# A change to a kernel

A Trainium2 kernel in raw Bass. Each change is traced through the code before it is run; then its result is given, and at the end why.

## The inputs

From the reference program:

~~~python
kernel_name = 'mk_adaln_attn_ffn_d1_seqx_r8_28af5c'
~~~

The reference program's inputs, by name, type and shape:

~~~text
x: float32 [16, 128, 128]
cond_1024: float32 [16, 128]
L0_cond_gate_w: float32 [384, 4]
L0_cond_gate_b: float32 [4]
L0_cond_time_w: float32 [128, 8]
L0_cond_time_b: float32 [8]
L0_cond_ew1: float32 [4, 128, 512]
L0_cond_eb1: float32 [4, 512]
L0_cond_ew2: float32 [4, 512, 128]
L0_cond_eb2: float32 [4, 128]
L0_cond_sw1: float32 [128, 512]
L0_cond_sb1: float32 [512]
L0_cond_sw2: float32 [512, 128]
L0_cond_sb2: float32 [128]
L0_attn_in_proj_w: float32 [772, 128]
L0_attn_conv_w: float32 [512, 4]
L0_attn_conv_b: float32 [512]
L0_attn_dt_bias: float32 [4]
L0_attn_A_log: float32 [4]
L0_attn_D: float32 [4]
L0_attn_norm_w: float32 [256]
L0_attn_out_proj_w: float32 [128, 256]
L0_cond2_weight_matrix: float32 [256, 128]
L0_cond2_W_proj: float32 [128, 128]
L0_cond2_b_proj: float32 [128]
L0_ffn_w1: float32 [512, 128]
L0_ffn_b1: float32 [512]
L0_ffn_w2: float32 [128, 512]
L0_ffn_b2: float32 [128]
~~~

## The kernel

This version passes the check below. Parts that the changes do not touch are left out, as marked.

~~~python
import concourse.bass as bass
from concourse import mybir
from contextlib import ExitStack
class Order:
    def __init__(self, eng, sem):
        self.eng, self.sem, self.count, self.turn, self.per = eng, sem, 0, None, 0
    def step(self, ins):
        self.count += 1
        ins.then_inc(self.sem, 1)
        return self.count
    def wait(self, mark=None):
        mark = self.count if mark is None else mark
        self.eng.wait_ge(self.sem, mark if self.turn is None else self.turn * self.per + mark)
    def link(self, ins):
        self.step(ins)
        self.wait()
    def enter(self, turn, per):
        self.turn, self.per, self.first = turn, per, self.count
    def leave(self, turns):
        assert self.count - self.first == self.per, (self.count - self.first, self.per)
        self.turn, self.count = None, self.first + turns * self.per
class Stage:
    def __init__(self, eng, sem, per):
        self.eng, self.sem, self.per, self.base, self.n = eng, sem, per, None, per
    def group(self, g):
        assert self.n == self.per, (self.n, self.per)
        self.base, self.n = g * self.per, 0
    def resume(self, g):
        self.base = g * self.per
    def step(self, ins):
        self.n += 1
        ins.then_inc(self.sem, 1)
        return self.n
    def wait(self, mark=None):
        self.eng.wait_ge(self.sem, self.base + (self.n if mark is None else mark))
    def link(self, ins):
        self.step(ins)
        self.wait()
def build(nc, x, cond, gate_w, gate_b, time_w, time_b, ew1, eb1, ew2, eb2, sw1, sb1, sw2, sb2,
# ... lines 40 to 44 left out
    ALU = mybir.AluOpType
    ACT = mybir.ActivationFunctionType
    AX = mybir.AxisListType
    P = 128
    B, L, DM = x.shape
    E = gate_w.shape[1]
    H = sw1.shape[1]
    HC = H // P
    DI = out_w.shape[1]
    JI = DI // P
    NH = dt_bias.shape[0]
    HD = DI // NH
    CD = conv_w.shape[0]
    JC = CD // P
    KW = conv_w.shape[1]
    F = f_w1.shape[0]
    FC = F // P
    GB = 4
    NG = B // GB
    GT = GB * L
    L3 = L // 3
    EPS = 1e-5
    MAGIC = 1.5 * 2.0 ** 23
    K = 2
    U = GB * K
    XS, WS, CS, IS = 8.0, 1024.0, 8.0, 64.0
    ctx = ExitStack()
    with ctx:
        def sb(name, shape, dt=f32):
            return ctx.enter_context(nc.sbuf_tensor(name, shape, dt))
        def sem(name):
            return ctx.enter_context(nc.semaphore(name))
        bank = [ctx.enter_context(nc.psum_tensor(f"bank{i}", [P, 512], f32)) for i in range(8)]
# ... lines 78 to 80 left out
        c_hi = sb("c_hi", [P, B * L], f16)
        c_lo = sb("c_lo", [P, B * L], f16)
# ... lines 83 to 93 left out
        C_SB1, C_CB, C_PB, C_NW, C_COND, C_END = 0, 4, 8, 9, 11, 27
# ... lines 95 to 100 left out
        TAP0 = DI + NH
        in_hi = sb("in_hi", [P, TAP0 + KW * CD], f16)
        in_lo = sb("in_lo", [P, TAP0 + KW * CD], f16)
# ... lines 104 to 167 left out
        xbc = sb("xbc", [P, JC, GT])
# ... lines 169 to 197 left out
        q1 = sb("q1", [P, GT], bf16)
        q1_T = sb("q1_T", [P, GT], bf16)
        h_pre = ffn_work[:, 0, :].rearrange("p (b f) -> p b f", f=F)
        h_act = ffn_work[:, 1, :].rearrange("p (b f) -> p b f", f=F)
# ... lines 202 to 205 left out
        names = """proj_in thirds_ready bias_in down_s_in downs_in ident_ready
# ... lines 207 to 212 left out
            c_T_psum c_hi_ready c_lo_ready res_ready dt_psum
            in_psum in_hi_ready in_ready out_psum out_ready in_tap_ready u_psum u_ready uw_psum uw_ready eb_psum eb_ready
            abs_done sum_psum wmean_ready w_q_ready w_qT_psum w_qT_ready
            dt_in dt_exp dt_w dt_ln dt_mul
            z_psum z_ready xbc_psum xbc_ready xD_ready res_b2_ready out_proj_psum v_b v_last v_c dA_ready xs_T_psum x_dt_ready g_psum bc_psum
            scan_done mix_ready y_psum y_g_ready y_sq_ready m_psum ss_psum ms_ready yr_ready
            r_grp_ready rT_psum rT_ready e_psum e_ready dA_grp_ready
# ... lines 220 to 222 left out
        x_in = [sem(f"x_in{g}") for g in range(NG)]
        X_BANK = (7, 4, 5, 3)
        ROWS = 5
        def col(c, n=1):
            return cols[:, c:c + n]
        def in_part(k):
            return slice(0, TAP0) if k is None else bass.ds(TAP0 + k * CD, CD)
        def ffn_bank(g, b):
            return bank[b % 2] if last(g) else bank[5 + b % 2]
        def q1_bank(g):
            return bank[4] if last(g) else bank[0] if isinstance(g, int) else bank[7]
        def last(g):
            return isinstance(g, int) and g == NG - 1
        def grp(t, g):
            return t[:, bass.ds(g * GB, GB), :].rearrange("p b d -> p (b d)")
        block = ctx.enter_context(nc.Block())
        @block.sync
        def _(sp):
            for g in range(NG):
# ... lines 242 to 248 left out
            sp.dma_start(down[:, 0:E * H].rearrange("p (c d) -> p c d", d=DM),
                         ew2.rearrange("e (c p) d -> p (e c) d", p=P)).then_inc(s["downs_in"], 16)
            for dst, src in ((eb1_rows[:, :], eb1), (b2_rows[0:E, :], eb2),
                             (b2_rows[E:E + 1, :], sb2.rearrange("(c p) -> c p", p=P))):
                sp.dma_start(dst, src).then_inc(s["bias_in"], 16)
            for dst, src in ((in_nat[:, :, :], in_w[0:6 * P, :].rearrange("(c p) d -> p c d", p=P)),
                             (in_nat_dt[:, :], in_w[6 * P:6 * P + NH, :]),
                             (conv_w_sb[:, :, :], conv_w.rearrange("(c p) k -> p c k", p=P)),
# ... lines 257 to 259 left out
                             (out_nat[:, :], out_w)):
                sp.dma_start(dst, src).then_inc(s["in_in"], 16)
            for dst, src in ((w1_nat[:, :, :], f_w1.rearrange("(c p) d -> p c d", p=P)), (w2_nat[:, :], f_w2),
                             (b1_sb[:, :], f_b1.partition_broadcast(P)), (b2_sb[:, :], f_b2.partition_broadcast(P))):
                sp.dma_start(dst, src).then_inc(s["ffn_in"], 16)
            sp.sem_inc(s["out_sent"], 16)
            with sp.Fori(0, NG) as g:
# ... lines 267 to 271 left out
        def _(pool):
# ... lines 273 to 277 left out
            for dst, src in ((gate_w_sb[:, :, :], gate_w.rearrange("(j p) e -> p j e", p=P)),
                             (gate_b_sb[:, :], gate_b.partition_broadcast(B)),
                             (time_w_sb[:, :], time_w),
                             (time_b_sb[:, :], time_b.partition_broadcast(B))):
                pool.dma_start(dst, src).then_inc(s["gate_in"], 16)
            pool.dma_start(mix_sb[:, :, :], mix_w.rearrange("(k p) c -> p k c", p=P)).then_inc(s["mix_in"], 16)
            order.step(pool.memset(mask[:, :], 1.0))
# ... lines 285 to 310 left out
            def bias_weights(g):
                pool.tensor_tensor(w_mask_T[:, :, :], w_T[:, bass.ds(g * GB, GB)].unsqueeze(2).broadcast_to([E + 1, GB, L]),
                                   mask_T[:, :].unsqueeze(1).broadcast_to([E + 1, GB, L]), ALU.mult)\
                    .then_inc(s["w_mask_T_ready"], 1)
            def residual(g):
                pool.wait_ge(s["y_added"], (g + 2) * GB)
                pool.tensor_tensor(grp(res, g), c_grp[:, :, :].rearrange("p b d -> p (b d)"), grp(x_tok, g), ALU.add)\
                    .then_inc(s["res_ready"], 1)
            def times_tap(k):
                pool.tensor_tensor(in_tap[:, :, :], in_nat[:, JI:, :],
                                   conv_w_sb[:, :, bass.ds(k, 1)].broadcast_to([P, JC, DM]), ALU.mult)\
                    .then_inc(s["in_tap_ready"], 1)
# ... lines 323 to 341 left out
            def times_D(g):
                pool.wait_ge(s["xbc_ready"], g * JC + JI)
                pool.wait_ge(s["y_g_ready"], (g + 1) * JI)
                pool.tensor_tensor(xD[:, :, :], xbc[:, 0:JI, :], D_col[:, :].unsqueeze(2).broadcast_to([P, JI, GT]),
                                   ALU.mult).then_inc(s["xD_ready"], 1)
            def norm_power(g):
                pool.wait_ge(s["ms_ready"], g + 1)
                pool.tensor_tensor(y_r[:, :], y_ms[:, :], minus_half[:, :], ALU.pow).then_inc(s["yr_ready"], 1)
            def add_b2(g):
                pool.wait_ge(s["r_grp_ready"], (g + 1) * GB)
                pool.tensor_tensor(res[:, bass.ds(g * GB, GB), :], r_grp[:, :, :],
                                   b2_sb[:, :].unsqueeze(1).broadcast_to([P, GB, DM]), ALU.add)\
                    .then_inc(s["res_b2_ready"], 1)
            def quant_power(g, k):
                pool.wait_ge(s[f"ms{k + 1}"], g + 1)
                pool.tensor_tensor(rr[:, k, :], ms[:, k, :], minus_half[:, :], ALU.pow)\
                    .then_inc(s[f"rr{k + 1}"], 1)
            def pool_turn(i, ssm=True, ffn=True):
                if ffn:
                    quant_power(i - 1, 0)
                if ssm:
                    times_D(i)
                    norm_power(i)
                if ffn:
                    quant_power(i - 1, 1)
                if ssm:
                    add_b2(i)
# ... lines 369 to 381 left out
        def _(act):
            small = ((cond, C_COND), (sb1.rearrange("(c p) -> c p", p=P), C_SB1),
                     (conv_b.rearrange("(c p) -> c p", p=P), C_CB), (proj_b.rearrange("(c p) -> c p", p=P), C_PB),
                     (norm_w.rearrange("(c p) -> c p", p=P), C_NW))
            for src, c in small:
                act.dma_start(rows[c:c + src.shape[0], :], src).then_inc(s["rows_in"], 16)
            assert len(small) == ROWS
            for g in range(NG):
# ... lines 390 to 392 left out
                act.wait_ge(s["thirds_ready"], g + 1)
                act.activation(x_hi[:, g * GT:(g + 1) * GT], bank[X_BANK[g]][:, :], ACT.Copy, scale=XS)\
                    .then_inc(s["x_hi_ready"], 1)
            act.wait_ge(s["cols_ready"], 1)
            act.activation(cond_silu[:, :], col(C_COND, B), ACT.Silu).then_inc(s["silu_ready"], 1)
            act.wait_ge(s["gl_ready"], 1)
            act.activation(prob[:, :], gl[:, :], ACT.Exp, bias=gmax[:, 0:1], accum_out=gsum[:, 0:1])\
                .then_inc(s["prob_exp"], 1)
            act.wait_ge(s["u_psum"], 1)
            act.activation(u_T[:, :], bank[7][:, 0:B], ACT.Gelu, bias=col(C_PB)).then_inc(s["u_ready"], 1)
            act.wait_ge(s["experts_in"], 16)
            for e in range(E):
                act.activation(up_hi[:, e * H:(e + 1) * H], up_nat[:, e, :], ACT.Copy, scale=WS)\
                    .then_inc(s["up_hi_ready"], 1)
            act.sem_inc(s["gelu_done"], 2)
            act.sem_inc(s["y_s_copied"], 1)
            def shared_gelu(g, c):
                act.wait_ge(s["up_s_done"], g * HC + c + 1)
                act.activation(hid_s[:, c, :], bank[c % 3][:, :], ACT.Gelu_apprx_tanh, bias=col(C_SB1 + c),
                               scale=1.0 / (XS * WS)).then_inc(s["gelu_s_done"], 1)
            def slot_gelu(g, u):
                act.wait_ge(s["pre_done"], g * U + u + 1)
                act.wait_ge(s["down_done"], g * U + u + 1)
                act.activation(hid[:, u % 4, :], pre[:, u % 2, :], ACT.Gelu_apprx_tanh).then_inc(s["gelu_done"], 1)
            def copy_shared(g, first):
                act.wait_ge(s["down_s_done"], g + 1)
                if not first:
                    act.wait_ge(s["c_T_psum"], g)
                    act.wait_ge(s["res_ready"], g)
                act.copy(c_grp[:, :, :].rearrange("p b d -> p (b d)"), bank[3][:, :]).then_inc(s["y_s_copied"], 1)
            def first_parts(g):
                act.wait_ge(s["c_T_psum"], g + 1)
                act.activation(c_hi[:, bass.ds(g * GT, GT)], bank[6][:, :], ACT.Copy, scale=CS)\
                    .then_inc(s["c_hi_ready"], 1)
            def in_first(k, n):
                act.wait_ge(s["in_psum"], n)
                at = in_part(k)
                act.activation(in_hi[:, at], bank[7][:, 0:TAP0 if k is None else CD], ACT.Copy, scale=IS)\
                    .then_inc(s["in_hi_ready"], 1)
            def act_group(g, more):
                for u in range(2, U):
                    slot_gelu(g, u)
                if more:
                    act.wait_ge(s["down_s_done"], g + 1)
                    for c in range(HC):
                        shared_gelu(g + 1, c)
                    slot_gelu(g + 1, 0)
                    slot_gelu(g + 1, 1)
                in_first(g, g + 2)
                first_parts(g)
                if more:
                    copy_shared(g + 1, False)
            for c in range(HC):
                shared_gelu(0, c)
            slot_gelu(0, 0)
            slot_gelu(0, 1)
            in_first(None, 1)
            act.wait_ge(s["ffn_in"], 64)
            act.activation(wabs[:, 0, :], w1_nat[:, :, :].rearrange("p c d -> p (c d)"), ACT.Abs,
                           accum_out=wsum[:, 0:1]).then_inc(s["abs_done"], 1)
            act.activation(wabs[:, 1, :], w2_nat[:, :], ACT.Abs, accum_out=wsum[:, 1:2]).then_inc(s["abs_done"], 1)
            copy_shared(0, True)
            with act.Fori(0, NG - 1) as g:
                act_group(g, True)
            act_group(NG - 1, False)
            act.sem_inc(s["e_ready"], 1)
            act.sem_inc(s["z_ready"], JI)
            for k, dst in enumerate((w1_qT[:, :], w2_qT[:, :, :].rearrange("p c d -> p (c d)"))):
                act.wait_ge(s["w_qT_psum"], k + 1)
                act.copy(dst, bank[6 - k][:, 0:256].bitcast(bf16)).then_inc(s["w_qT_ready"], 1)
            act.activation(A_pos[:, :], A_sb[:, :], ACT.Exp).then_inc(s["dt_exp"], 1)
            act.wait_ge(s["dt_in"], 1)
            act.activation(dt_t[1][:, :], dt_t[0][:, :], ACT.Exp, scale=-1.0).then_inc(s["dt_exp"], 1)
            act.wait_ge(s["dt_w"], 1)
            act.activation(dt_t[3][:, :], dt_t[2][:, :], ACT.Ln).then_inc(s["dt_ln"], 1)
            act.wait_ge(s["dt_mul"], 1)
            act.activation(dA_all[:, :, :].rearrange("p b h -> p (b h)"), dt_t[0][:, :], ACT.Exp, scale=-1.0)\
                .then_inc(s["dt_exp"], 1)
            def silu_x(g, j):
                act.wait_ge(s["xbc_psum"], g * JC + j + 1)
                if j < JI:
                    act.wait_ge(s["xs_T_psum"], (g + 1) * 2)
                    act.wait_ge(s["xD_ready"], g + 1)
                else:
                    act.wait_ge(s["g_psum"], g + 1)
                act.activation(xbc[:, j, :], bank[j % 2][:, :], ACT.Silu, bias=col(C_CB + j),
                               scale=1.0 / (CS * IS)).then_inc(s["xbc_ready"], 1)
            def silu_z(g, j):
                act.wait_ge(s["z_psum"], g * JI + j + 1)
                act.wait_ge(s["y_g_ready"], (g + 1) * JI)
                act.activation(z_act[:, j, :], bank[j][:, :], ACT.Silu, scale=1.0 / (CS * IS)).then_inc(s["z_ready"], 1)
            def squares(g):
                for j in range(JI):
                    act.wait_ge(s["y_g_ready"], (g + 1) * JI + j + 1)
                    act.activation(y_sq[:, j, :], y_g[:, j, :], ACT.Square).then_inc(s["y_sq_ready"], 1)
            def copy_r_T(g):
                act.wait_ge(s["rT_psum"], g + 1)
                act.copy(r_T[:, :], bank[2][:, :]).then_inc(s["rT_ready"], 1)
            def copy_e(g):
                act.wait_ge(s["e_psum"], g + 1)
                act.copy(grp(e_all, g), bank[3][:, :]).then_inc(s["e_ready"], 1)
            def squares_1(g):
                for b in range(GB):
                    act.activation(sq_scr[:, b, 0:DM], e_all[:, bass.ds(g * GB + b, 1), :].rearrange("p b d -> p (b d)"),
                                   ACT.Square, accum_out=ssq[:, 0, b:b + 1]).then_inc(s["ssq1"], 1)
            def copy_q1_T(g):
                act.wait_ge(s["q1T_psum"], g + 1)
                act.copy(q1_T[:, :], q1_bank(g)[:, 0:GT // 2].bitcast(bf16)).then_inc(s["q1T_ready"], 1)
            def gelu(g, b):
                act.wait_ge(s["h_pre_ready"], g * GB + b + 1)
                act.activation(h_act[:, b, :], h_pre[:, b, :], ACT.Gelu).then_inc(s["h_act_ready"], 1)
            def squares_2(g, b):
                act.wait_ge(s["h_act_ready"], g * GB + b + 1)
                act.activation(sq_scr[:, b, :], h_act[:, b, :], ACT.Square,
                               accum_out=ssq[:, 1, b:b + 1]).then_inc(s["ssq2"], 1)
            def copy_q2_T(g, b):
                act.wait_ge(s["q2T_psum"], g * GB + b + 1)
                act.copy(q2_T[:, b, :], ffn_bank(g, b)[:, 0:F // 2].bitcast(bf16)).then_inc(s["q2T_ready"], 1)
            def act_turn(i, proj=True, ssm=True, ffn=True):
                if proj:
                    silu_x(i + 1, 0)
# ... lines 514 to 573 left out
        def _(dve):
            order = Order(dve, s["v_order"])
            v, link = nc.vector, order.link
            def exact_parts(whole, rest, parts, n):
                for k in range(3):
                    link(v.tensor_copy(parts[0:n, k, :], whole))
                    if k < 2:
                        link(v.tensor_tensor(rest[0:n, k, :], whole, parts[0:n, k, :], ALU.subtract))
                        whole = rest[0:n, k, :]
            def x_second(g):
                dve.wait_ge(s["x_hi_ready"], g + 1)
                at = slice(g * GT, (g + 1) * GT)
                v.scalar_tensor_tensor(out=x_lo[:, at], in0=bank[X_BANK[g]][:, :], scalar=XS, in1=x_hi[:, at],
                                       op0=ALU.mult, op1=ALU.subtract).then_inc(s["x_lo_ready"], 1)
            def up_second(e, n):
                dve.wait_ge(s["up_hi_ready"], n)
                v.scalar_tensor_tensor(out=up_lo[:, e * H:(e + 1) * H], in0=up_nat[:, e, :], scalar=WS,
                                       in1=up_hi[:, e * H:(e + 1) * H], op0=ALU.mult, op1=ALU.subtract)\
                    .then_inc(s["up_lo_ready"], 1)
# ... lines 593 to 675 left out
            def slot_pre(g, u):
                dve.wait_ge(s["up_done"], g * U + u + 1)
                dve.wait_ge(s["gelu_done"], g * U + u + 1)
                bias = slot_bias[:, :, :, :].rearrange("p b k c -> p (b k) c")[:, bass.ds(g * U + u, 1), :]
                v.scalar_tensor_tensor(out=pre[:, u % 2, :].rearrange("p (c t) -> p c t", t=L),
                                       in0=bank[(u + 1) % 3][:, :].rearrange("p (c t) -> p c t", t=L),
                                       scalar=1.0 / (XS * WS),
                                       in1=bias.rearrange("p o c -> p (o c)").unsqueeze(2).broadcast_to([P, HC, L]),
                                       op0=ALU.mult, op1=ALU.add).then_inc(s["pre_done"], 1)
            def add_slots(g):
                dve.wait_ge(s["y_s_copied"], g + 2)
                for k in range(K):
                    dve.wait_ge(s["down_done"], 4 + (g + 1) * U - K + k + 1)
                    for b in range(GB):
                        if k:
                            dve.wait_ge(s["v_order"], v0 + g * GB + b + 1)
                        w = w_slot[:, bass.ds(g * GB + b, 1), k]
                        ins = v.scalar_tensor_tensor(out=c_grp[:, b, :], in0=bank[4 + k][:, b * DM:(b + 1) * DM],
                                                     scalar=w, in1=c_grp[:, b, :], op0=ALU.mult, op1=ALU.add)
                        ins.then_inc(s["y_added"] if k else s["v_order"], 1)
            def second_parts(g):
                dve.wait_ge(s["c_hi_ready"], g + 1)
                v.scalar_tensor_tensor(out=c_lo[:, bass.ds(g * GT, GT)], in0=bank[6][:, :], scalar=CS,
                                       in1=c_hi[:, bass.ds(g * GT, GT)], op0=ALU.mult, op1=ALU.subtract)\
                    .then_inc(s["c_lo_ready"], 1)
            def in_second(k, n):
                dve.wait_ge(s["in_hi_ready"], n)
                at = in_part(k)
                v.scalar_tensor_tensor(out=in_lo[:, at], in0=bank[7][:, 0:TAP0 if k is None else CD], scalar=IS,
                                       in1=in_hi[:, at], op0=ALU.mult, op1=ALU.subtract).then_inc(s["in_ready"], 1)
            def vector_group(g, more):
                for u in range(2, U):
                    slot_pre(g, u)
                add_slots(g)
                if more:
                    slot_pre(g + 1, 0)
                    slot_pre(g + 1, 1)
                in_second(g, g + 2)
                second_parts(g)
            for g in range(1, NG):
                x_second(g)
            slot_pre(0, 0)
            slot_pre(0, 1)
            in_second(None, 1)
            dve.wait_ge(s["out_psum"], 1)
            for j in range(JI):
                order.step(v.tensor_scalar(out_T[:, j, :], bank[6][:, j * P:(j + 1) * P], col(C_NW + j), None, ALU.mult))
            for h in range(NH):
                lo = h % 2 * HD
                order.step(v.tensor_copy(D_col[lo:lo + HD, h // 2:h // 2 + 1], D_all[lo:lo + HD, h:h + 1]))
            order.wait()
            dve.sem_inc(s["out_ready"], 1)
            dve.wait_ge(s["sum_psum"], 1)
            link(v.tensor_scalar(wmean[:, :], bank[7][:, 0:2], 1.0 / (F * DM), 1e-5, ALU.mult, ALU.max))
            link(v.reciprocal(wscale[:, :], wmean[:, :]))
            dve.sem_inc(s["wmean_ready"], 1)
            exact_parts(uw[:, :], uw_rest, uw_parts, B)
            v0 = order.count
            with dve.Fori(0, NG - 1) as g:
                vector_group(g, True)
            vector_group(NG - 1, False)
            order.count += NG * GB
            dve.wait_ge(s["dt_psum"], 1)
# ... lines 739 to 766 left out
            def x_times_dt(g):
                for m in range(2):
                    dve.wait_ge(s["xs_T_psum"], g * 2 + 2 + m + 1)
                    dtb = dt_all[:, bass.ds(g * GB + 2 * m, 2), :].rearrange("p b h -> p (b h)")
                    v.tensor_tensor(x_dt[:, 2 * m:2 * m + 2, :].rearrange("p b (h q) -> p (b h) q", q=HD),
                                    bank[2 + m][:, :].rearrange("p (m q) -> p m q", q=HD),
                                    dtb.unsqueeze(2).broadcast_to([P, 2 * NH, HD]),
                                    ALU.mult).then_inc(s["x_dt_ready"], 1)
            def scan(g, b):
                dve.wait_ge(s["bc_psum"], g * GB + b + 1)
                if b >= 2:
                    dve.wait_ge(s["mix_ready"], g * GB + b - 1)
                v.tensor_tensor_scan(out=decay[:, b % 2, :], data0=bank[5 + b % 2][:, :],
                                     data1=ident4[:, :, :].rearrange("p h t -> p (h t)"), initial=0.0,
                                     op0=ALU.mult, op1=ALU.add).then_inc(s["scan_done"], 1)
            def mix(g, b):
                dve.wait_ge(s["scan_done"], g * GB + b + 1)
                if b == 0:
                    dve.wait_ge(s["g_psum"], g + 2)
                if b >= 2:
                    dve.wait_ge(s["y_psum"], g * GB + b - 1)
                v.tensor_tensor(mixer[:, b % 2, :].rearrange("p (h t) -> p h t", t=L),
                                decay[:, b % 2, :].rearrange("p (h t) -> p h t", t=L),
                                bank[4][:, b * L:(b + 1) * L].unsqueeze(1).broadcast_to([P, NH, L]),
                                ALU.mult).then_inc(s["mix_ready"], 1)
            def gate_y(g):
                own_b.group(g)
                dve.wait_ge(s["z_ready"], (g + 2) * JI)
                dve.wait_ge(s["xD_ready"], g + 2)
                dve.wait_ge(s["y_psum"], (g + 1) * GB)
                for j in range(JI):
                    own_b.step(v.tensor_tensor(y_g[:, j, :], bank[2 + j][:, :], xD[:, j, :], ALU.add))
                for j in range(JI):
                    own_b.wait(j + 1)
                    v.tensor_tensor(y_g[:, j, :], y_g[:, j, :], z_act[:, j, :], ALU.mult)\
                        .then_inc(s["y_g_ready"], 1)
            def mean_square(g):
                dve.wait_ge(s["ss_psum"], g + 1)
                v.tensor_scalar(y_ms[:, :], bank[7][:, 0:GB], 1.0 / DI, EPS, ALU.mult, ALU.add)\
                    .then_inc(s["ms_ready"], 1)
            def add_residual(g):
                dve.wait_ge(s["out_proj_psum"], g + 1)
                dve.wait_ge(s["yr_ready"], g + 1)
                dve.wait_ge(s["res_b2_ready"], g + 1)
                for b in range(GB):
                    v.scalar_tensor_tensor(out=r_grp[:, b, :], in0=bank[4][:, b * DM:(b + 1) * DM],
                                           scalar=y_r[:, b:b + 1],
                                           in1=res[:, bass.ds(g * GB + b, 1), :].rearrange("p b d -> p (b d)"),
                                           op0=ALU.mult, op1=ALU.add).then_inc(s["r_grp_ready"], 1)
            def own_of(g):
                return own_last if last(g) else own_c
            def largest_1(g):
                own_of(g).group(0 if last(g) else g)
                dve.wait_ge(s["e_ready"], g + 2)
                own_of(g).step(v.tensor_reduce(amax[:, 0, :], e_all[:, bass.ds(g * GB, GB), :], AX.X, ALU.max,
                                           apply_absolute_value=True))
            def mean_squares(g, k):
                dve.wait_ge(s[f"ssq{k + 1}"], (g + 1) * GB)
                v.tensor_scalar(ms[:, k, :], ssq[:, k, :], 1.0 / (DM, F)[k], EPS, ALU.mult, ALU.add)\
                    .then_inc(s[f"ms{k + 1}"], 1)
            def scales(g, k):
                if k == 1:
                    dve.wait_ge(s["y_out_ready"], g + 1)
                dve.wait_ge(s[f"rr{k + 1}"], g + 1)
                own_of(g).wait()
                link = own_of(g).link
                link(v.tensor_tensor(cl[:, k, :], amax[:, k, :], rr[:, k, :], ALU.mult))
                link(v.tensor_scalar(cl[:, k, :], cl[:, k, :], 1e-5, None, ALU.max))
                own_of(g).step(v.tensor_scalar(qk[:, k, :], cl[:, k, :], 1.0 / 127.0, wmean[:, k:k + 1], ALU.mult, ALU.mult))
                link(v.reciprocal(inv[:, k, :], cl[:, k, :]))
                link(v.scalar_tensor_tensor(out=qm[:, k, :], in0=inv[:, k, :], scalar=127.0, in1=rr[:, k, :],
                                            op0=ALU.mult, op1=ALU.mult))
            def round_1(g):
                for b in range(GB):
                    own_of(g).step(v.tensor_scalar(q1_f[:, b * DM:(b + 1) * DM],
                                               e_all[:, bass.ds(g * GB + b, 1), :].rearrange("p b d -> p (b d)"),
                                               qm[:, 0, b:b + 1], MAGIC, ALU.mult, ALU.add))
                own_of(g).wait()
                v.tensor_scalar(q1[:, :], q1_f[:, :], MAGIC, None, ALU.subtract).then_inc(s["q1_ready"], 1)
            def scale_h(g, b):
                dve.wait_ge(s["h_psum"], g * GB + b + 1)
                v.scalar_tensor_tensor(out=h_pre[:, b, :], in0=ffn_bank(g, b)[:, :], scalar=qk[:, 0, b:b + 1],
                                       in1=b1_sb[:, :], op0=ALU.mult, op1=ALU.add).then_inc(s["h_pre_ready"], 1)
            def largest_2(g, b):
                dve.wait_ge(s["h_act_ready"], g * GB + b + 1)
                own_of(g).step(v.tensor_reduce(amax[:, 1, b:b + 1], h_act[:, b, :], AX.X, ALU.max,
                                           apply_absolute_value=True))
            def round_2(g, first=0, end=GB):
                marks = {}
                for b in range(first, end):
                    marks[b] = (own_of(g).step(v.tensor_scalar(q2_f[:, b, :], h_act[:, b, :], qm[:, 1, b:b + 1], MAGIC,
                                                            ALU.mult, ALU.add)))
                    if b > first:
                        own_of(g).wait(marks[b - 1])
                        v.tensor_scalar(q2[:, b - 1, :], q2_f[:, b - 1, :], MAGIC, None, ALU.subtract)\
                            .then_inc(s["q2_ready"], 1)
                own_of(g).wait()
                v.tensor_scalar(q2[:, end - 1, :], q2_f[:, end - 1, :], MAGIC, None, ALU.subtract)\
                    .then_inc(s["q2_ready"], 1)
            def output(g):
                dve.wait_ge(s["o_psum"], g + 1)
                dve.wait_ge(s["out_sent"], g * 16 + 16)
                dve.wait_ge(s["res_b2_ready"], g + 2)
                for b in range(GB):
                    ins = v.scalar_tensor_tensor(out=y_out[:, b, :], in0=bank[7][:, b * DM:(b + 1) * DM],
                                                 scalar=qk[:, 1, b:b + 1],
                                                 in1=res[:, bass.ds(g * GB + b, 1), :].rearrange("p b d -> p (b d)"),
                                                 op0=ALU.mult, op1=ALU.add)
                ins.then_inc(s["y_out_ready"], 1)
# ... lines 876 to 953 left out
        def _(pe):
# ... lines 955 to 965 left out
            pe.wait_ge(s["proj_in"], 16)
            mm(bank[7][:, 0:B], proj_sb[:, :], col(C_COND, B), start=True, stop=True).then_inc(s["u_psum"], 1)
            pe.wait_ge(s["silu_ready"], 1)
            pe.wait_ge(s["gate_in"], 64)
# ... lines 970 to 973 left out
            ins.then_inc(s["gate_psum"], 1)
            def three(dst, w_hi, w_lo, m_hi, m_lo):
                mm(dst, w_hi, m_hi, start=True, stop=False)
                mm(dst, w_hi, m_lo, start=False, stop=False)
                return mm(dst, w_lo, m_hi, start=False, stop=True)
            def shared_up(g, c, first=False):
                if c == 3:
                    pe.wait_ge(s["gelu_s_done"], g * HC + 1)
                elif not first:
                    pe.wait_ge(s["pre_done"], g * U - 2 + c)
                w = slice(E * H + c * P, E * H + (c + 1) * P)
                at = bass.ds(g * GT, GT)
                three(bank[c % 3][:, :], up_hi[:, w], up_lo[:, w], x_hi[:, at], x_lo[:, at])\
                    .then_inc(s["up_s_done"], 1)
            def shared_down(g):
                pe.wait_ge(s["y_s_copied"], g + 1)
                pe.wait_ge(s["gelu_s_done"], (g + 1) * HC)
                pe.wait_ge(s["w_mask_T_ready"], g + 1)
                for b in range(GB):
                    dst = bank[3][:, b * DM:(b + 1) * DM]
                    mm(dst, w_mask_T[:, b, :], b2_rows[:, :], start=True, stop=False)
                    for c in range(HC):
                        ins = mm(dst, hid_s[:, c, b * L:(b + 1) * L], down[:, E * H + c * DM:E * H + (c + 1) * DM],
                                 start=False, stop=(c == HC - 1))
                ins.then_inc(s["down_s_done"], 1)
            def slot_up(g, u, e_at):
                if u < 3:
                    pe.wait_ge(s["gelu_s_done"], g * HC + u + 2)
                else:
                    pe.wait_ge(s["pre_done"], g * U + u - 2)
                at = bass.ds(g * GT + u // K * L, L)
                for c in range(HC):
                    w = bass.ds(e_at + c * P, P)
                    ins = three(bank[(u + 1) % 3][:, c * L:(c + 1) * L], up_hi[:, w], up_lo[:, w],
                                x_hi[:, at], x_lo[:, at])
                ins.then_inc(s["up_done"], 1)
            def slot_down(g, u, e_at):
                if u < K:
                    pe.wait_ge(s["y_added"], (g + 1) * GB)
                pe.wait_ge(s["gelu_done"], 2 + g * U + u + 1)
                b, k = divmod(u, K)
                for c in range(HC):
                    ins = mm(bank[4 + k][:, b * DM:(b + 1) * DM], hid[:, u % 4, c * L:(c + 1) * L],
                             down[:, bass.ds(e_at + c * DM, DM)], start=(c == 0), stop=(c == HC - 1))
                ins.then_inc(s["down_done"], 1)
            def transpose_c(g):
                pe.wait_ge(s["y_added"], (g + 2) * GB)
                pe.wait_ge(s["c_lo_ready"], g + 1)
                for b in range(GB):
                    ins = tr(bank[6][:, b * L:(b + 1) * L], c_grp[:, b, :], ident[:, :])
                ins.then_inc(s["c_T_psum"], 1)
            def slot_experts(first, n):
                _, values = nc.values_load_multi_w_load_instructions(
                    offset[0:1, bass.ds(first, n)], engines=(mybir.EngineType.PE,), min_val=0, max_val=(E - 1) * H,
                    skip_runtime_bounds_check_because="the gate keeps the offsets within the weights")
                return values
# ... lines 1030 to 1047 left out
            pe.wait_ge(s["mix_in"], 16)
            mm(bank[7][0:B, 0:P], u_T[:, :], mix_sb[:, 0, :], start=True, stop=True).then_inc(s["uw_psum"], 1)
            pe.sem_inc(s["down_done"], 4)
            pe.wait_ge(s["sent_ready"], 1)
            pe.wait_ge(s["up_lo_ready"], E + 1)
# ... lines 1053 to 1066 left out
            shared_down(0)
            pe.wait_ge(s["in_ready"], 1)
            pe.wait_ge(s["abs_done"], 2)
            mm(bank[7][:, 0:2], ones[:, :], wsum[:, :], start=True, stop=True).then_inc(s["sum_psum"], 1)
            pe.wait_ge(s["downs_in"], 16)
            def transpose_tap(g):
                pe.wait_ge(s["in_tap_ready"], g + 1)
                pe.wait_ge(s["in_ready"], g + 1)
                for c in range(JC):
                    ins = tr(bank[7][:, c * P:(c + 1) * P], in_tap[:, c, :], ident[:, :])
                ins.then_inc(s["in_psum"], 1)
            def tensor_group(g, more):
                e_at = slot_experts(g * U, U)
                for u in range(2, U):
                    slot_up(g, u, e_at[u])
                    slot_down(g, u - 2, e_at[u - 2])
                if more:
                    shared_up(g + 1, 0)
                slot_down(g, U - 2, e_at[U - 2])
                if more:
                    shared_up(g + 1, 1)
                slot_down(g, U - 1, e_at[U - 1])
                if more:
                    shared_up(g + 1, 2)
                    shared_up(g + 1, 3)
                    e_next = slot_experts((g + 1) * U, K)
                    slot_up(g + 1, 0, e_next[0])
                    slot_up(g + 1, 1, e_next[1])
                transpose_tap(g)
                transpose_c(g)
                if more:
                    shared_down(g + 1)
            with pe.Fori(0, NG - 1) as g:
                tensor_group(g, True)
            tensor_group(NG - 1, False)
            pe.wait_ge(s["in_ready"], KW + 1)
            pe.wait_ge(s["c_lo_ready"], NG + 1)
            for b in range(B):
                at = slice(b * L, (b + 1) * L)
                w = slice(DI, DI + NH)
                ins = three(bank[7][:, b * NH:(b + 1) * NH], c_hi[:, at], c_lo[:, at], in_hi[:, w], in_lo[:, w])
            ins.then_inc(s["dt_psum"], 1)
            for k, (q, bk) in enumerate(((w1_q, 6), (w2_q, 5))):
                pe.wait_ge(s["w_q_ready"], k + 1)
                for c in range(FC):
                    src = q[:, c, :] if k == 0 else q[:, c * P:(c + 1) * P]
                    ins = tr(bank[bk][:, c * P // 2:(c + 1) * P // 2].bitcast(bf16), src, identb[:, :])
                ins.then_inc(s["w_qT_psum"], 1)
            def conv_proj(g, j):
                if j < 2:
                    pe.wait_ge(s["z_ready"], g * JI + j + 1)
                else:
                    pe.wait_ge(s["xbc_ready"], g * JC + j - 1)
                dst = bank[j % 2][:, :].rearrange("p (b t) -> p b t", t=L)
                hi = c_hi[:, bass.ds(g * GT, GT)].rearrange("p (b t) -> p b t", t=L)
                lo = c_lo[:, bass.ds(g * GT, GT)].rearrange("p (b t) -> p b t", t=L)
                for k in range(KW):
                    w0 = TAP0 + (KW - 1 - k) * CD + j * P
                    w = slice(w0, w0 + P)
                    to, of = slice(k, L), slice(0, L - k)
                    mm(dst[:, :, to], in_hi[:, w], hi[:, :, of], start=(k == 0), stop=False)
                    mm(dst[:, :, to], in_hi[:, w], lo[:, :, of], start=False, stop=False)
                    ins = mm(dst[:, :, to], in_lo[:, w], hi[:, :, of], start=False, stop=(k == KW - 1))
                ins.then_inc(s["xbc_psum"], 1)
            def z_proj(g, j):
                pe.wait_ge(s["xbc_ready"], g * JC + 2 + j + 1)
                w, at = slice(j * P, (j + 1) * P), bass.ds(g * GT, GT)
                three(bank[j][:, :], in_hi[:, w], in_lo[:, w], c_hi[:, at], c_lo[:, at]).then_inc(s["z_psum"], 1)
            def transpose_x(g):
                pe.wait_ge(s["xbc_ready"], g * JC + JI)
                pe.wait_ge(s["e_ready"], g + 1)
                for b in range(GB):
                    for j in range(JI):
                        ins = tr(bank[2 + b // 2][:, (b % 2 * JI + j) * P:(b % 2 * JI + j + 1) * P],
                                 xbc[:, j, b * L:(b + 1) * L], ident[:, :])
                    if b % 2:
                        ins.then_inc(s["xs_T_psum"], 1)
            def c_dot_b(g):
                pe.wait_ge(s["xbc_ready"], (g + 1) * JC)
                for b in range(GB):
                    ins = mm(bank[4][:, b * L:(b + 1) * L], xbc[:, JI, b * L:(b + 1) * L],
                             xbc[:, JI + 1, b * L:(b + 1) * L], start=True, stop=True)
                ins.then_inc(s["g_psum"], 1)
            def spread_decays(g, b):
                if b >= 2:
                    pe.wait_ge(s["scan_done"], g * GB + b - 1)
                for h in range(NH):
                    for k in range(3):
                        ins = mm(bank[5 + b % 2][:, h * L:(h + 1) * L],
                                 dA_parts[:, k, bass.ds((g * GB + b) * NH + h, 1)].broadcast_to([P, P]), identb[:, :],
                                 start=(k == 0), stop=(k == 2))
                ins.then_inc(s["bc_psum"], 1)
            def heads(g, b):
                pe.wait_ge(s["mix_ready"], g * GB + b + 1)
                pe.wait_ge(s["x_dt_ready"], g * 2 + 2)
                for h in range(NH):
                    lo = h % 2 * HD
                    ins = mm(bank[2 + h // 2][lo:lo + HD, b * L:(b + 1) * L], x_dt[:, b, h * HD:(h + 1) * HD],
                             mixer[:, b % 2, h * L:(h + 1) * L], start=True, stop=True)
                ins.then_inc(s["y_psum"], 1)
            def out_proj(g, batches):
                pe.wait_ge(s["y_g_ready"], (g + 2) * JI)
                for b in batches:
                    for j in range(JI):
                        ins = mm(bank[4][:, b * DM:(b + 1) * DM], y_g[:, j, b * L:(b + 1) * L], out_T[:, j, :],
                                 start=(j == 0), stop=(j == JI - 1))
                if GB - 1 in batches:
                    ins.then_inc(s["out_proj_psum"], 1)
            def sum_squares(g):
                pe.wait_ge(s["y_sq_ready"], (g + 1) * JI)
                for b in range(GB):
                    for j in range(JI):
                        ins = mm(bank[7][:, b:b + 1], y_sq[:, j, b * L:(b + 1) * L], ones[:, 0:1],
                                 start=(j == 0), stop=(j == JI - 1))
                ins.then_inc(s["ss_psum"], 1)
            def transpose_r(g):
                pe.wait_ge(s["r_grp_ready"], (g + 1) * GB)
                for b in range(GB):
                    ins = tr(bank[2][:, b * L:(b + 1) * L], r_grp[:, b, :], ident[:, :])
                ins.then_inc(s["rT_psum"], 1)
            def mix_condition(g):
                mm(bank[3][:, :], zeros[:, :], w1_qT[:, :], start=True, stop=False)
                for b in range(GB):
                    for k in range(3):
                        mm(bank[3][:, b * P:(b + 1) * P], identb[:, bass.ds(g * GB + b, 1)].broadcast_to([P, P]),
                           uw_parts[:, k, :], start=False, stop=False)
            def mix_product(g):
                pe.wait_ge(s["rT_ready"], g + 1)
                for b in range(GB):
                    ins = mm(bank[3][:, b * P:(b + 1) * P], r_T[:, b * L:(b + 1) * L], mix_sb[:, 1, :],
                             start=False, stop=(b == GB - 1))
                ins.then_inc(s["e_psum"], 1)
            def transpose_q1(g):
                pe.wait_ge(s["q1_ready"], g + 1)
                if not last(g):
                    pe.wait_ge(s["y_out_ready"], g + 1)
                for b in range(GB):
                    ins = tr(q1_bank(g)[:, b * L // 2:(b + 1) * L // 2].bitcast(bf16), q1[:, b * DM:(b + 1) * DM],
                             identb[:, :])
                ins.then_inc(s["q1T_psum"], 1)
            def ffn_up(g, b, scanned=False):
                pe.wait_ge(s["q1T_ready"], g + 1)
                if scanned:
                    pe.wait_ge(s["scan_done"], (g + 1) * GB + 3 + b)
                if b >= 2:
                    pe.wait_ge(s["h_pre_ready"], g * GB + b - 1)
                mm(ffn_bank(g, b)[:, :], q1_T[:, b * L:(b + 1) * L], w1_qT[:, :], start=True, stop=True)\
                    .then_inc(s["h_psum"], 1)
            def transpose_q2(g, b):
                pe.wait_ge(s["q2_ready"], g * GB + b + 1)
                if b >= 2:
                    pe.wait_ge(s["q2T_ready"], g * GB + b - 1)
                for c in range(FC):
                    ins = tr(ffn_bank(g, b)[:, c * L // 2:(c + 1) * L // 2].bitcast(bf16),
                             q2[:, b, c * P:(c + 1) * P], identb[:, :])
                ins.then_inc(s["q2T_psum"], 1)
            def ffn_down(g):
                if last(g):
                    pe.wait_ge(s["y_out_ready"], g + 1)
                for b in range(GB):
                    pe.wait_ge(s["q2T_ready"], g * GB + b + 1)
                    for c in range(FC):
                        ins = mm(bank[7][:, b * DM:(b + 1) * DM], q2_T[:, b, c * L:(c + 1) * L], w2_qT[:, c, :],
                                 start=(c == 0), stop=(c == FC - 1))
                ins.then_inc(s["o_psum"], 1)
            def tensor_turn(i, proj=True, ssm=True, ffn=True):
                if ssm:
                    transpose_x(i)
                    c_dot_b(i)
                    spread_decays(i, 0)
                    spread_decays(i, 1)
                if proj:
                    conv_proj(i + 1, 0)
                if ssm:
                    heads(i, 0)
                    spread_decays(i, 2)
                    heads(i, 1)
                    spread_decays(i, 3)
                if ffn:
                    transpose_q1(i - 1)
                if proj:
                    conv_proj(i + 1, 1)
                if ffn:
                    ffn_up(i - 1, 0, ssm)
                    ffn_up(i - 1, 1, ssm)
                if ssm:
                    heads(i, 2)
                    heads(i, 3)
                if proj:
                    conv_proj(i + 1, 2)
                if ffn:
                    ffn_up(i - 1, 2)
                    ffn_up(i - 1, 3)
                if ssm:
# ... lines 1261 to 1263 left out
                    mix_condition(i)
                if proj:
                    conv_proj(i + 1, 3)
                    for j in range(JI):
                        z_proj(i + 1, j)
                if ssm:
                    transpose_r(i)
# ... lines 1271 to 1280 left out
            pe.sem_inc(s["g_psum"], 1)
# ... lines 1282 to 1323 left out
_INS = ["x", "cond_1024", "L0_cond_gate_w", "L0_cond_gate_b", "L0_cond_time_w", "L0_cond_time_b", "L0_cond_ew1",
# ... lines 1325 to 1328 left out
def kernel(**inputs):
# ... lines 1330 to 1335 left out
    for name in _INS:
        a = _np.ascontiguousarray(inputs[name])
        arrays[f"in_{name}"] = a
        args.append(nc.dram_tensor(f"in_{name}", a.shape, _mybir.dt.from_np(a.dtype), kind="ExternalInput").ap())
    args.append(nc.dram_tensor("out_dram", inputs["x"].shape, _mybir.dt.float32, kind="ExternalOutput").ap())
# ... lines 1341 to 1344 left out
~~~

## The check

Each version is built for the chip and then run in the instruction-level simulator with its race detector on. The run must end, and the outputs must be finite and agree with the reference within bounds. A version can fail by a data race, a semaphore race, a deadlock, NaN or inf, wrong values, a read of memory that it has not written, or a refusal by the build. The simulator fills memory that was never written with NaN and refuses most reads of bytes that still belong to an earlier tile. The race detector takes semaphore waits and drains, with what follows from them, as order. Queue order serves between TensorE's matmuls and transposes, except in the row-tile case below; on another engine it does not order a compute instruction's write after an earlier compute instruction's read, whatever the distance. It also counts as data races, when nothing orders them, two engines on one PSUM bank and 32-partition quadrant, reads included; two matmuls from different row tiles of one tiling mode into one bank and quadrant; and two Pool instructions in which different Q7 cores both read or both write the same 16 partitions, the cores being counted from each operand's start partition. A wait on an engine's compute instruction covers its earlier compute instructions. Most reads of SBUF or PSUM bytes last written under another tensor's name are refused, padding included.

## Change 1, to the kernel above

~~~diff
--- before.py
+++ after.py
@@ -229,6 +229,8 @@
             return slice(0, TAP0) if k is None else bass.ds(TAP0 + k * CD, CD)
         def ffn_bank(g, b):
             return bank[b % 2] if last(g) else bank[5 + b % 2]
+        def proj_bank(g, j):
+            return bank[(0, 1, 3, 4)[j]] if isinstance(g, int) and g == 0 else bank[j % 2]
         def q1_bank(g):
             return bank[4] if last(g) else bank[0] if isinstance(g, int) else bank[7]
         def last(g):
@@ -406,6 +408,7 @@
                     .then_inc(s["up_hi_ready"], 1)
             act.sem_inc(s["gelu_done"], 2)
             act.sem_inc(s["y_s_copied"], 1)
+            act.sem_inc(s["z_ready"], JI)
             def shared_gelu(g, c):
                 act.wait_ge(s["up_s_done"], g * HC + c + 1)
                 act.activation(hid_s[:, c, :], bank[c % 3][:, :], ACT.Gelu_apprx_tanh, bias=col(C_SB1 + c),
@@ -432,13 +435,15 @@
             def act_group(g, more):
                 for u in range(2, U):
                     slot_gelu(g, u)
+                    if not more and u == 4:
+                        in_first(g, g + 2)
                 if more:
                     act.wait_ge(s["down_s_done"], g + 1)
                     for c in range(HC):
                         shared_gelu(g + 1, c)
                     slot_gelu(g + 1, 0)
                     slot_gelu(g + 1, 1)
-                in_first(g, g + 2)
+                    in_first(g, g + 2)
                 first_parts(g)
                 if more:
                     copy_shared(g + 1, False)
@@ -456,7 +461,6 @@
                 act_group(g, True)
             act_group(NG - 1, False)
             act.sem_inc(s["e_ready"], 1)
-            act.sem_inc(s["z_ready"], JI)
             for k, dst in enumerate((w1_qT[:, :], w2_qT[:, :, :].rearrange("p c d -> p (c d)"))):
                 act.wait_ge(s["w_qT_psum"], k + 1)
                 act.copy(dst, bank[6 - k][:, 0:256].bitcast(bf16)).then_inc(s["w_qT_ready"], 1)
@@ -475,7 +479,7 @@
                     act.wait_ge(s["xD_ready"], g + 1)
                 else:
                     act.wait_ge(s["g_psum"], g + 1)
-                act.activation(xbc[:, j, :], bank[j % 2][:, :], ACT.Silu, bias=col(C_CB + j),
+                act.activation(xbc[:, j, :], proj_bank(g, j)[:, :], ACT.Silu, bias=col(C_CB + j),
                                scale=1.0 / (CS * IS)).then_inc(s["xbc_ready"], 1)
             def silu_z(g, j):
                 act.wait_ge(s["z_psum"], g * JI + j + 1)
@@ -706,11 +710,13 @@
             def vector_group(g, more):
                 for u in range(2, U):
                     slot_pre(g, u)
+                    if not more and u == 5:
+                        in_second(g, g + 2)
                 add_slots(g)
                 if more:
                     slot_pre(g + 1, 0)
                     slot_pre(g + 1, 1)
-                in_second(g, g + 2)
+                    in_second(g, g + 2)
                 second_parts(g)
             for g in range(1, NG):
                 x_second(g)
@@ -1075,11 +1081,34 @@
                 for c in range(JC):
                     ins = tr(bank[7][:, c * P:(c + 1) * P], in_tap[:, c, :], ident[:, :])
                 ins.then_inc(s["in_psum"], 1)
+            def conv_proj(g, j):
+                if j < 2:
+                    pe.wait_ge(s["z_ready"], g * JI + j + 1)
+                elif proj_bank(g, j) is bank[j % 2]:
+                    pe.wait_ge(s["xbc_ready"], g * JC + j - 1)
+                dst = proj_bank(g, j)[:, :].rearrange("p (b t) -> p b t", t=L)
+                hi = c_hi[:, bass.ds(g * GT, GT)].rearrange("p (b t) -> p b t", t=L)
+                lo = c_lo[:, bass.ds(g * GT, GT)].rearrange("p (b t) -> p b t", t=L)
+                for k in range(KW):
+                    w0 = TAP0 + (KW - 1 - k) * CD + j * P
+                    w = slice(w0, w0 + P)
+                    to, of = slice(k, L), slice(0, L - k)
+                    mm(dst[:, :, to], in_hi[:, w], hi[:, :, of], start=(k == 0), stop=False)
+                    mm(dst[:, :, to], in_hi[:, w], lo[:, :, of], start=False, stop=False)
+                    ins = mm(dst[:, :, to], in_lo[:, w], hi[:, :, of], start=False, stop=(k == KW - 1))
+                ins.then_inc(s["xbc_psum"], 1)
+            def z_proj(g, j):
+                own = proj_bank(g, 2) is not bank[0]
+                pe.wait_ge(s["xbc_ready"], j + 1 if own else g * JC + 2 + j + 1)
+                w, at = slice(j * P, (j + 1) * P), bass.ds(g * GT, GT)
+                three(bank[j][:, :], in_hi[:, w], in_lo[:, w], c_hi[:, at], c_lo[:, at]).then_inc(s["z_psum"], 1)
             def tensor_group(g, more):
                 e_at = slot_experts(g * U, U)
                 for u in range(2, U):
                     slot_up(g, u, e_at[u])
                     slot_down(g, u - 2, e_at[u - 2])
+                    if not more and u == 3:
+                        transpose_tap(g)
                 if more:
                     shared_up(g + 1, 0)
                 slot_down(g, U - 2, e_at[U - 2])
@@ -1092,14 +1121,16 @@
                     e_next = slot_experts((g + 1) * U, K)
                     slot_up(g + 1, 0, e_next[0])
                     slot_up(g + 1, 1, e_next[1])
-                transpose_tap(g)
+                    transpose_tap(g)
+                else:
+                    pe.wait_ge(s["in_ready"], KW + 1)
+                    conv_proj(0, 0)
                 transpose_c(g)
                 if more:
                     shared_down(g + 1)
             with pe.Fori(0, NG - 1) as g:
                 tensor_group(g, True)
             tensor_group(NG - 1, False)
-            pe.wait_ge(s["in_ready"], KW + 1)
             pe.wait_ge(s["c_lo_ready"], NG + 1)
             for b in range(B):
                 at = slice(b * L, (b + 1) * L)
@@ -1112,28 +1143,11 @@
                     src = q[:, c, :] if k == 0 else q[:, c * P:(c + 1) * P]
                     ins = tr(bank[bk][:, c * P // 2:(c + 1) * P // 2].bitcast(bf16), src, identb[:, :])
                 ins.then_inc(s["w_qT_psum"], 1)
-            def conv_proj(g, j):
-                if j < 2:
-                    pe.wait_ge(s["z_ready"], g * JI + j + 1)
+            def transpose_x(g):
+                if isinstance(g, int) and g == 0:
+                    pe.wait_ge(s["xbc_ready"], JC)
                 else:
-                    pe.wait_ge(s["xbc_ready"], g * JC + j - 1)
-                dst = bank[j % 2][:, :].rearrange("p (b t) -> p b t", t=L)
-                hi = c_hi[:, bass.ds(g * GT, GT)].rearrange("p (b t) -> p b t", t=L)
-                lo = c_lo[:, bass.ds(g * GT, GT)].rearrange("p (b t) -> p b t", t=L)
-                for k in range(KW):
-                    w0 = TAP0 + (KW - 1 - k) * CD + j * P
-                    w = slice(w0, w0 + P)
-                    to, of = slice(k, L), slice(0, L - k)
-                    mm(dst[:, :, to], in_hi[:, w], hi[:, :, of], start=(k == 0), stop=False)
-                    mm(dst[:, :, to], in_hi[:, w], lo[:, :, of], start=False, stop=False)
-                    ins = mm(dst[:, :, to], in_lo[:, w], hi[:, :, of], start=False, stop=(k == KW - 1))
-                ins.then_inc(s["xbc_psum"], 1)
-            def z_proj(g, j):
-                pe.wait_ge(s["xbc_ready"], g * JC + 2 + j + 1)
-                w, at = slice(j * P, (j + 1) * P), bass.ds(g * GT, GT)
-                three(bank[j][:, :], in_hi[:, w], in_lo[:, w], c_hi[:, at], c_lo[:, at]).then_inc(s["z_psum"], 1)
-            def transpose_x(g):
-                pe.wait_ge(s["xbc_ready"], g * JC + JI)
+                    pe.wait_ge(s["xbc_ready"], g * JC + JI)
                 pe.wait_ge(s["e_ready"], g + 1)
                 for b in range(GB):
                     for j in range(JI):
@@ -1235,7 +1249,7 @@
                     c_dot_b(i)
                     spread_decays(i, 0)
                     spread_decays(i, 1)
-                if proj:
+                if proj and not (isinstance(i, int) and i < 0):
                     conv_proj(i + 1, 0)
                 if ssm:
                     heads(i, 0)
~~~

### Trace

1. The diff, in order.
 - `proj_bank(g, j)`: banks 0, 1, 3, 4 for a Python-int g of 0, else bank j % 2.
 - ACT: `sem_inc(s["z_ready"], JI)` moves from after the last group to the setup.
 - ACT: in the last group `in_first` moves to after slot_gelu 4 (bank 7, in_hi, in_psum, in_hi_ready).
 - ACT: silu_x reads `proj_bank(g, j)`.
 - DVE: in the last group `in_second` moves to after slot_pre 5 (bank 7, in_lo, in_ready).
 - PE: conv_proj and z_proj are defined earlier. At g = 0, conv_proj j = 2, 3 has no wait and z_proj waits for `j + 1`.
 - PE: the last group's transpose_tap moves to after slot_down 1; the wait for in_ready KW + 1 and `conv_proj(0, 0)` go before transpose_c.
 - PE: transpose_x(0) waits for JC; turn -1 skips conv_proj(0, 0).

2. Numbers: GB = 4, K = 2 and U = 8. The printed bank layouts give L = DM = 128 and GT = 512, and `X_BANK` has NG = 4 entries. The in_nat slices give 768 projection rows, so JI = 2, JC = 4, CD = 512; KW = 4. The old wait for in_ready KW + 1 = 5 equals in_second(None) plus four groups. The count is unchanged.

3. Can the early taps deadlock in group 3? PE runs up 2, down 0, up 3, down 1, then transpose_tap(3), which waits for in_ready ≥ 4 and in_tap_ready ≥ 4. in_ready 4 is in_second(2), which DVE issues in trip 2 after slot_pre(3,0) and (3,1). Their ups were issued in PE trip 2. in_second(2) needs in_hi_ready 4 from ACT trip 2, after gelus (3,0) and (3,1), and those need nothing of PE group 3. `down_done` for gelu (3,1) asks 26, which is 4 initial plus 22 slots, reached in group 2. That wait clears.

4. in_tap_ready 4 is Pool's times_tap(3). The order of Pool's group calls is in the lines left out. The printed `residual(g)` waits for y_added (g+2)*GB, so a times_tap(3) queued behind residual(3) would matter, but no printed line puts it there. times_tap itself names only in_nat, conv_w_sb and in_tap. This remains a risk, not a finding.

5. ACT in group 3: gelus 2, 3, 4, then in_first(3, 5) waiting for in_psum 5. gelu 4 needs pre 4, hence up 4, which PE issues after transpose_tap(3); in_psum 5 has then already been issued. gelu 4 also needs down_done 29 = 4 + 24 + 1, slot_down 0 of the group. No cycle.

6. DVE: pre 2 to 5, then in_second waits for in_hi_ready 5. pre 5 needs up 5, and gelu_done 30 = 2 initial + 28, meaning gelu 3 of the group. in_first sits after gelu 4, which needs only pre 4. ACT never waits for in_second, so gelu 5 proceeds after in_first. pre 6 and 7 follow, then add_slots. PE's up 7 asks pre_done 24 + 5, already met by pre 4. This closes too.

7. Bank 7: transpose_tap(3) overwrites what in_first(2) and in_second(2) read. in_ready ≥ 4 covers DVE's read, and DVE had waited on ACT's in_hi_ready. The dt matmuls write bank 7 after PE's wait for in_ready 5, still ahead of them in `tensor_group(NG - 1, False)`. The moved wait loses no cover.

8. conv_proj(0, 0) writes bank 0 before transpose_c(3). Who last reads bank 0? slot_pre(3, u) reads bank (u+1)%3: u = 2 and 5 read bank 0, u = 3 and 6 bank 1. PE has passed slot_down 7, which waits for gelu_done 2 + 24 + 8 = 34. gelu 7 waited for pre_done 32, covering pres 5 and 6. The former z_ready position is not needed for bank 0 or bank 1. Shared gelu reads of those banks are earlier ACT instructions, covered likewise.

9. Operands of conv_proj(0, 0): all in_hi and in_lo taps are covered by in_ready 5. c_hi and c_lo columns 0 to 511 come from first_parts(0) and second_parts(0). transpose_c(g) waits for c_lo_ready g + 1. The final wait for NG + 1 shows one initial increment, so transpose_c(1) requiring 2 covers second_parts(0), which itself waited for c_hi. Group 3 writes other columns. Nothing is read unwritten.

10. Does anything overwrite bank 0 before silu_x(0, 0)? PE next issues transpose_c in bank 6, dt in bank 7, and weight transposes in banks 6 and 5. The next printed bank 0 write is z_proj(0, 0), waiting for xbc_ready ≥ 1, exactly that silu's increment. z_proj(0, 1) waits for 2, after silu_x(0, 1) reads bank 1. The old wait for xbc_ready 1 at conv_proj(0, 2) shows no initial increments fill these values.

11. Turn -1: conv_proj(0, 1) needs z_ready 2, given at setup. conv_proj(0, 2) writes bank 3 without a wait. Its last reader, ACT copy_shared(3), precedes add_slots(3) through y_s_copied 5; PE's transpose_c(3) waited for y_added 20. conv_proj(0, 3) writes bank 4, read by add_slots(3) at k = 0; those DVE reads precede the last y_added increment. Both banks are free.

12. The increments of xbc_psum remain j = 0, 1, 2, 3, so silu_x(0, j) waits for j + 1 and reads the bank of the same j. `proj_bank` picks equally on both engines if group 0 is an int on both. It comes from turn -1, which must differ from the SSM turns by its flags. The calls are in the omitted parts of act_turn/tensor_turn; the printed `isinstance(i, int) and i < 0` fits. A second conv_proj(0, 0) would need a register -1, which no line suggests.

13. Turn 0: transpose_x(0) writes banks 2 and 3. Bank 3 was read by silu_x(0, 2), covered by the wait for JC = 4. c_dot_b(0) writes bank 4 after xbc_ready 4 as well, so silu_x(0, 3) has finished. Turn 0 has no ffn, so its call is separate, with int g. Group 1 returns to banks 0 and 1: conv_proj(1, 0) waits for z_ready 3, after silu_z(0, 0) read bank 0; conv_proj(1, 2) waits for xbc_ready 5.

14. z_ready totals are unchanged: 2 early, then two per group. gate_y(0) still asks 4, which needs both silu_z(0). The early values 1 and 2 can be met only by the initial increment, since silu_z needs z_psum from later PE work. No ambiguous wait arises.

15. Shapes and rules: each convolution group fits one 512-column fp32 bank and starts at k = 0 over the full width, so later taps add onto set bits. The Trainium skill's PSUM page says first_mm clears the bank's bits; no other group is open in banks 0, 1, 3 or 4 then. ACT and DVE reads of PSUM are legal, and no memory is added.

16. Forecast: the version should pass. The riskiest new access is the unwaited write of bank 4 (and of bank 3) at group 0, closed by transpose_c's wait for y_added 20 and, for the next overwrite, by transpose_x(0)'s wait for JC. The remaining doubt is Pool's unprinted order around times_tap(3), which would show as a deadlock.

Verdict before the run: it passes the check (chance of passing: 83 in 100).

### Result

The version passed the check.

## Why change 1 passed

A near version failed with a data race:

~~~text
PsumBankConflict: PSUM bank conflict (core 0): PE WRITE(bank3) and the earlier Activation READ(bank3) both use PSUM bank 3, partitions 0-31, and nothing orders them: the earlier instruction is Activation instruction #89 and engine PE is only synchronized with Activation instructions through #88.
Prior Instruction I-439 : ACT Activation wait:S[g_psum]>=1 out=[dt.float32@xbc_set+1024:[[2048, 128], [1, 512]]] in=[dt.float32@bank3_set:[[512, 128], [1, 512]], dt.float32@cols_set+6:[[27, 128], [1, 1]], 0.001953125, 0] func=ActivationFunctionType.Silu  update:S[xbc_ready]++1
[cut]
~~~

From that version to this one:

~~~diff
--- before.py
+++ after.py
@@ -1145,5 +1145,8 @@
                 ins.then_inc(s["w_qT_psum"], 1)
             def transpose_x(g):
-                pe.wait_ge(s["xbc_ready"], g * JC + JI)
+                if isinstance(g, int) and g == 0:
+                    pe.wait_ge(s["xbc_ready"], JC)
+                else:
+                    pe.wait_ge(s["xbc_ready"], g * JC + JI)
                 pe.wait_ge(s["e_ready"], g + 1)
                 for b in range(GB):
~~~

The rule comes from the message and from the Trainium skill's PSUM page: two engines may not use one PSUM bank and 32-partition quadrant without order. The new `proj_bank` puts group 0's convolution outputs j = 2 and j = 3 in banks 3 and 4, where `silu_x` reads them. `transpose_x(0)` writes banks 2 and 3 soon afterwards, and this is where the change could break most easily.

In the near version, `transpose_x(0)` waited for `g * JC + JI` = 2, which covers only `silu_x(0, 0)` and `silu_x(0, 1)`. The `z_proj` waits, `j + 1` = 1 and 2, reach no further. The message shows the Silu that reads bank 3 and writes `xbc_set+1024`, which is j = 2 at 512 elements each. It is Activation instruction #89, and PE is synchronized only through #88. The PE writer is not printed; it is likely the transpose in `transpose_x(0)`.

The line `pe.wait_ge(s["xbc_ready"], JC)` raises the wait to 4, so the reads of banks 3 and 4 have both ended. In the earlier passing kernel 2 was enough, because `silu_x` read only `bank[j % 2]`. Later groups still do.

The first writes of banks 3 and 4 are kept right by `transpose_c(3)`, which waits for y_added 20.

On a chip. No chip run of this version is shown, and a pass in the simulator leaves that open.

The trace in hindsight. The forecast was right. Step 13 decided it: it names bank 3's reader `silu_x(0, 2)` and the wait for JC = 4. Step 4 left Pool's call order open, and the pass shows that it does not deadlock in the simulated run. Steps 12 and 13 rested on left-out turn calls: the int group on both engines, and turn 0 without ffn. The pass fits both but does not print them.

To carry over. When one group's outputs move to other PSUM banks, find the next writer of each new bank and check that its wait counts past the last read there, since its old threshold may have been set for input data alone.
